# Per-batch adapter matmul with residual, then convolved-mean sigmoid gating of rows

A Trainium2 kernel in raw Bass, and a series of changes to it. Each change is traced through the code, then its result is given.

For each of 8 batches the kernel multiplies x by the transposed adapter weight in four chunks of 512 output columns, adds x, and scales each row by one plus a sigmoid of the convolved row means. The sync engine loads 32-row blocks into two `raw` buffers. The vector engine transposes them into `turned`, the scalar engine rounds them to `x_hi` or `w_hi`, and the vector engine and GpSimd form the remainders `x_lo` and `w_lo`. The tensor engine sums three products per slice into one of two PSUM sets of four banks, the vector engine adds the residual and takes masked row sums, three small matmuls with `band` do the convolution, and the scalar engine gates and stores. Every hand-over between engines is a counted semaphore, with 8 slabs per chunk and 32 per batch.

## The reference

~~~python
import numpy as np
import jax
import jax.numpy as jnp
def _softmax(x, axis=-1):
    return jax.nn.softmax(x, axis=axis)
def _gelu(x):
    return jax.nn.gelu(x, approximate=True)
def _silu(x):
    return jax.nn.silu(x)
def _sigmoid(x):
    return jax.nn.sigmoid(x)
def _layernorm(x, axis=-1, eps=1e-05):
    m = jnp.mean(x, axis=axis, keepdims=True)
    v = jnp.var(x, axis=axis, keepdims=True)
    return (x - m) / jnp.sqrt(v + eps)
def _scatter_add(tgt, idx, src, axis=0):
    return tgt.at[idx].add(src)
def _segment_sum(src, seg, n):
    return jax.ops.segment_sum(src, seg, n)
kernel_name = 'mk_cond_resid_d2_seqx_r2_a4591e'
def setup_inputs(seed: int=0):
    np.random.seed(seed)
    _w = jnp.asarray
    def _rec_inputs():
        import jax
        import jax.numpy as jnp
        _rk = jax.random.key(seed)
        x = -7.109e-05 + 0.9999 * jax.random.normal(jax.random.fold_in(_rk, 1), (8, 512, 2048), jnp.float32)
        _lenS = 512 - jax.random.randint(jax.random.fold_in(_rk, 7), (8,), 0, max(1, 512 // 4) + 1, jnp.int32)
        _lenS2 = 512 - jax.random.randint(jax.random.fold_in(_rk, 8), (8,), 0, max(1, 512 // 4) + 1, jnp.int32)
        itok_B_0_15 = jax.random.randint(jax.random.fold_in(_rk, 11), (8,), 0, 16, jnp.int32)
        itok_B_9_3973 = jax.random.randint(jax.random.fold_in(_rk, 12), (8,), 9, 1987, jnp.int32)
        return (x, itok_B_0_15, itok_B_9_3973)
    x, itok_B_0_15, itok_B_9_3973 = _rec_inputs()
    def _L0_cond_setup():
        import jax, jax.numpy as jnp
        import numpy as np
        MAX_LORAS = 16
        IN, OUT = (2048, 2048)
        B, S = (8, 1024)
        key = jax.random.key(seed)
        k1, k2, k3 = jax.random.split(key, 3)
        x = jax.random.normal(k1, (B, S, IN), dtype=jnp.float32)
        adapter_ids = jax.random.randint(k2, (B,), 0, MAX_LORAS)
        weight = jax.random.normal(k3, (MAX_LORAS, OUT, IN), dtype=jnp.float32) * 0.02
        return {'x': x, 'adapter_ids': adapter_ids, 'weight': weight}
    _L0_cond_all = _L0_cond_setup()
    _L0_cond_in = {k: v for k, v in _L0_cond_all.items() if k in ('weight',)}
    del _L0_cond_all
    def _L1_cond_setup():
        import jax, jax.numpy as jnp
        import numpy as np
        from jax import lax
        B, E, T = (32, 256, 2048)
        K = 5
        PAD = (K - 1) // 2
        key = jax.random.key(seed)
        k1, k2, k3 = jax.random.split(key, 3)
        x = jax.random.normal(k1, (B, E, T), dtype=jnp.float32)
        length = jax.random.randint(k2, (B,), 1, T + 1, dtype=jnp.int64)
        conv_w = jax.random.normal(k3, (1, 1, K), dtype=jnp.float32) * (1.0 / np.sqrt(K))
        return {'x': x, 'length': length, 'conv_w': conv_w}
    _L1_cond_all = _L1_cond_setup()
    _L1_cond_in = {k: v for k, v in _L1_cond_all.items() if k in ('conv_w',)}
    del _L1_cond_all
    return {'x': x, 'itok_B_0_15': itok_B_0_15, 'itok_B_9_3973': itok_B_9_3973, 'L0_cond_weight': _L0_cond_in['weight'], 'L1_cond_conv_w': _L1_cond_in['conv_w']}
def reference(x, itok_B_0_15, itok_B_9_3973, L0_cond_weight, L1_cond_conv_w):
    import jax
    import jax.numpy as jnp
    def _L0_cond_ref(x, adapter_ids, weight):
        import jax, jax.numpy as jnp
        import numpy as np
        MAX_LORAS = 16
        IN, OUT = (2048, 2048)
        B, S = (8, 1024)
        w = weight[adapter_ids]
        return jnp.einsum('bsi,boi->bso', x, w)
    def _L1_cond_ref(x, length, conv_w):
        import jax, jax.numpy as jnp
        import numpy as np
        from jax import lax
        B, E, T = (32, 256, 2048)
        K = 5
        PAD = (K - 1) // 2
        mask = (jnp.arange(T)[None, :] < length[:, None]).astype(x.dtype)
        denom = length.astype(x.dtype)[:, None]
        y = jnp.einsum('bet,bt->be', x, mask) / denom
        yc = lax.conv_general_dilated(y[:, None, :], conv_w, window_strides=(1,), padding=[(PAD, PAD)], dimension_numbers=('NCH', 'OIH', 'NCH'))[:, 0, :]
        gate = jax.nn.sigmoid(yc)
        return x * gate[:, :, None]
    x = x + _L0_cond_ref(x, itok_B_0_15, L0_cond_weight)
    x = x + _L1_cond_ref(x, itok_B_9_3973, L1_cond_conv_w)
    return x
_drawn_inputs = setup_inputs
def setup_inputs(seed=0):
    import zlib
    import numpy as np
    out = dict(_drawn_inputs(seed))
    spreads = {}
    factors = {'L1_cond_conv_w': 4.09}
    for name, (base, spread) in spreads.items():
        noise = np.random.default_rng([zlib.crc32(name.encode()), seed]).standard_normal(out[name].shape)
        drawn = base * np.exp(spread * noise) if base else spread * noise
        out[name] = jnp.asarray(drawn.astype(out[name].dtype))
    for name, factor in factors.items():
        out[name] = (out[name] * factor).astype(out[name].dtype)
    return out
~~~

## The kernel

This version passes the check below.

~~~python
from contextlib import ExitStack
import concourse.bass as bass
from concourse import mybir
ALU = mybir.AluOpType
ACT = mybir.ActivationFunctionType
AX_X = mybir.AxisListType.X
F32 = mybir.dt.float32
F32R = mybir.dt.float32r
BF16 = mybir.dt.bfloat16
I32 = mybir.dt.int32
P = 128
BLK = 32
QUADS = P // BLK
ROWS = 512
def lora_gate_program(nc, x, adapter_ids, lengths, weight, conv_w, out):
    B, S, D = x.shape
    ADAPTERS, OUT_DIM, _ = weight.shape
    TAPS = conv_w.shape[-1]
    PAD = (TAPS - 1) // 2
    assert S == ROWS and OUT_DIM == D and D % (QUADS * BLK) == 0
    CHUNKS = OUT_DIM // ROWS
    ST = S // P
    SLICES = D // P
    SLAB = 2
    SLABS = SLICES // SLAB
    PIECES = 2
    PSLABS = SLABS // PIECES
    PCOLS = D // QUADS // PIECES
    RB = ROWS // BLK
    SETS = 2
    OPERANDS = CHUNKS + 1
    LOAD_INC = 16 * QUADS
    x_v = x.rearrange("n (c b) (q g i) -> n q g b c i", b=BLK, q=QUADS, g=PIECES)
    w_v = weight.rearrange("a (m c b) (q g i) -> a m q g b c i", m=CHUNKS, b=BLK, q=QUADS, g=PIECES)
    res_v = x.rearrange("n (t p) (m j) -> n m p t j", p=P, m=CHUNKS)
    out_v = out.rearrange("n (t p) (m j) -> n m p t j", p=P, m=CHUNKS)
    with ExitStack() as ctx:
        def sb(name, shape, dt=F32):
            return ctx.enter_context(nc.sbuf_tensor(name, shape, dt))
        def sem(name):
            return ctx.enter_context(nc.semaphore(name))
        raw = [sb(f"raw{i}", [P, RB, PCOLS]) for i in range(2)]
        x_hi = sb("x_hi", [P, SLICES, ROWS], F32R)
        x_lo = sb("x_lo", [P, SLICES, ROWS], F32R)
        w_hi = sb("w_hi", [P, SLICES, ROWS], F32R)
        w_lo = sb("w_lo", [P, SLICES, ROWS], F32R)
        turned = [sb(f"turned{i}", [P, SLAB, ROWS]) for i in range(2)]
        x1 = sb("x1", [P, ST, D])
        column = sb("column", [P, ROWS])
        masked = [sb(f"masked{i}", [P, ROWS], BF16) for i in range(2)]
        band = sb("band", [P, 3, P])
        ids = sb("ids", [1, B], I32)
        len_i = sb("len_i", [P, B], I32)
        len_f = sb("len_f", [P, CHUNKS, B])
        len_inv = sb("len_inv", [P, B])
        taps = sb("taps", [P, TAPS])
        part = sb("part", [P, ST, CHUNKS])
        total = sb("total", [P, ST])
        mean = sb("mean", [P, ST + 2])
        gate = sb("gate", [P, ST])
        gate1 = sb("gate1", [P, ST])
        psum = ctx.enter_context(nc.psum_tensor("psum", [P, SETS, ST, ROWS], F32))
        consts_loaded = sem("consts_loaded")
        ids_loaded = sem("ids_loaded")
        raw_loaded = [sem(f"raw_loaded{i}") for i in range(2)]
        raw_turned = [sem(f"raw_turned{i}") for i in range(2)]
        x_hi_ready = sem("x_hi_ready")
        w_hi_ready = sem("w_hi_ready")
        x_lo_ready = sem("x_lo_ready")
        w_lo_ready = sem("w_lo_ready")
        slab_used = sem("slab_used")
        sums_ready = sem("sums_ready")
        set_free = [sem(f"set_free{i}") for i in range(SETS)]
        residual_loaded = [sem(f"residual_loaded{m}") for m in range(CHUNKS)]
        added = sem("added")
        summed = sem("summed")
        total_ready = sem("total_ready")
        mean_ready = sem("mean_ready")
        conv_ready = sem("conv_ready")
        gate_read = sem("gate_read")
        gate_ready = sem("gate_ready")
        scaled = sem("scaled")
        stored = [sem(f"stored{m}") for m in range(CHUNKS)]
        iota_ready = sem("iota_ready")
        band_steps = sem("band_steps")
        setup_steps = sem("setup_steps")
        block = ctx.enter_context(nc.Block())
        def x_piece(g):
            return 2 * g
        def w_piece(m, g):
            return 2 * g + 1 if m == 0 else 2 * PIECES + (m - 1) * PIECES + g
        def before(b, n):
            return OPERANDS * PIECES // 2 * b + n // 2
        @block.sync
        def _(sp):
            sp.dma_start(ids[:, :], adapter_ids.rearrange("(a n) -> a n", a=1)).then_inc(ids_loaded, 16)
            sp.wait_ge(ids_loaded, 16)
            def load(b, n, source, wait=True):
                if wait:
                    sp.wait_ge(raw_turned[n % 2], PSLABS * before(b, n))
                for q in range(QUADS):
                    sp.dma_start(raw[n % 2][BLK * q:BLK * (q + 1)], source(q)).then_inc(raw_loaded[n % 2], 16)
            def load_x(b, g, wait=True):
                load(b, x_piece(g), lambda q: x_v[bass.ds(b, 1), q, g].rearrange("n b c i -> (n b) c i"), wait)
            def load_w(b, adapter, m, g, wait=True):
                load(b, w_piece(m, g),
                     lambda q: w_v[bass.ds(adapter, 1), m, q, g].rearrange("n b c i -> (n b) c i"), wait)
            def adapter_of(b):
                return sp.value_load(ids[0:1, bass.ds(b, 1)], min_val=0, max_val=ADAPTERS - 1)
            def batch_rest(b):
                adapter = adapter_of(b)
                for g in range(PIECES):
                    load_w(b, adapter, 1, g)
                for m in range(CHUNKS):
                    sp.wait_ge(stored[m], b * 16)
                    sp.dma_start(x1[:, :, m * ROWS:(m + 1) * ROWS],
                                 res_v[bass.ds(b, 1), m].rearrange("n p t j -> (n p) t j")
                                 ).then_inc(residual_loaded[m], 16)
                for m in range(2, CHUNKS):
                    for g in range(PIECES):
                        load_w(b, adapter, m, g)
            def batch_first(b, wait_from=0):
                adapter = adapter_of(b)
                for g in range(PIECES):
                    load_x(b, g, x_piece(g) >= wait_from)
                    load_w(b, adapter, 0, g, w_piece(0, g) >= wait_from)
            batch_first(0, wait_from=2)
            with sp.Fori(0, B - 1) as b:
                batch_rest(b)
                batch_first(b + 1)
            batch_rest(B - 1)
            for m in range(CHUNKS):
                sp.wait_ge(stored[m], B * 16)
        def slab(t, k):
            return t[:, k * SLAB:(k + 1) * SLAB, :]
        @block.vector
        def _(dve):
            step = [0]
            def chain(ins, s=setup_steps):
                step[0] += 1
                ins.then_inc(s, 1)
                dve.wait_ge(s, step[0])
            dve.wait_ge(consts_loaded, 32)
            chain(nc.vector.memset(mean[:, :], 0.0))
            chain(nc.vector.tensor_copy(len_f[:, 0, :], len_i[:, :]))
            chain(nc.vector.reciprocal(len_inv[:, :], len_f[:, 0, :]))
            for m in range(1, CHUNKS):
                chain(nc.vector.tensor_scalar(len_f[:, m, :], len_f[:, 0, :], -float(m * ROWS), None, ALU.add))
            dve.wait_ge(iota_ready, 2)
            distance = turned[0][:, 0, 0:3 * P].rearrange("p (n m) -> p n m", n=3)
            term = turned[1][:, 0, 0:3 * P].rearrange("p (n m) -> p n m", n=3)
            chain(nc.vector.tensor_scalar(band[:, :, :], distance, 0.0, taps[:, 0:1], ALU.is_equal, ALU.mult))
            for j in range(1, TAPS):
                chain(nc.vector.tensor_scalar(term, distance, float(j), taps[:, j:j + 1], ALU.is_equal, ALU.mult))
                chain(nc.vector.tensor_tensor(band[:, :, :], band[:, :, :], term, ALU.add))
            def turn(b, n, t, to):
                src = raw[n % 2][:, :, t * SLAB * BLK:(t + 1) * SLAB * BLK]
                dve.wait_ge(raw_loaded[n % 2], LOAD_INC * (before(b, n) + 1))
                nc.vector.transpose(to[:, :, :].rearrange("p j (c b) -> p j c b", b=BLK),
                                    src.rearrange("p c (j a) -> p j c a", a=BLK)).then_inc(raw_turned[n % 2], 1)
            def turn_chunk(b, m):
                for k in range(SLABS):
                    done = (b * CHUNKS + m) * SLABS + k
                    dve.wait_ge(slab_used, done - SLABS + 1)
                    dve.wait_ge(w_lo_ready, done - 1)
                    if m == 1 and k == 0:
                        dve.wait_ge(x_lo_ready, (b + 1) * SLABS)
                    turn(b, w_piece(m, k // PSLABS), k % PSLABS, turned[k % 2])
            def turn_first(b, first=False):
                for k in range(SLABS):
                    done = b * CHUNKS * SLABS + k
                    if not first:
                        dve.wait_ge(slab_used, done - SLABS + 1)
                        if k == 0:
                            dve.wait_ge(w_lo_ready, done - 1)
                    if k > 0:
                        dve.wait_ge(x_lo_ready, b * SLABS + k)
                    turn(b, x_piece(k // PSLABS), k % PSLABS, turned[0])
                    if not first or k > 0:
                        dve.wait_ge(w_lo_ready, done)
                    turn(b, w_piece(0, k // PSLABS), k % PSLABS, turned[1])
                    dve.wait_ge(x_hi_ready, b * SLABS + k + 1)
                    nc.vector.tensor_tensor(slab(x_lo, k), turned[0][:, :, :], slab(x_hi, k).bitcast(F32),
                                            ALU.subtract).then_inc(x_lo_ready, 1)
            def finish_chunk(b, m):
                n = b * CHUNKS + m
                cols = slice(m * ROWS, (m + 1) * ROWS)
                dve.wait_ge(residual_loaded[m], (b + 1) * 16)
                for t in range(ST + 1):
                    if t < ST:
                        if t < ST - 1:
                            dve.wait_ge(sums_ready, n * (ST - 1) + t + 1)
                        else:
                            dve.wait_ge(slab_used, (n + 1) * SLABS)
                        nc.vector.tensor_tensor(x1[:, t, cols], psum[:, m % SETS, t, :], x1[:, t, cols],
                                                ALU.add).then_inc(set_free[m % SETS], 1)
                    if t > 0:
                        dve.wait_ge(set_free[m % SETS], (b * (CHUNKS // SETS) + m // SETS) * ST + t)
                        if t > 2:
                            dve.wait_ge(summed, n * ST + t - 2)
                        nc.vector.scalar_tensor_tensor(
                            out=masked[t % 2][:, :], in0=column[:, :], scalar=len_f[:, m, bass.ds(b, 1)],
                            in1=x1[:, t - 1, cols], op0=ALU.is_lt, op1=ALU.mult,
                            accum_out=part[:, t - 1, m:m + 1]).then_inc(summed, 1)
            def row_means(b):
                dve.wait_ge(summed, (b + 1) * CHUNKS * ST)
                nc.vector.tensor_reduce(total[:, :], part[:, :, :], AX_X, ALU.add).then_inc(total_ready, 1)
                dve.wait_ge(total_ready, b + 1)
                nc.vector.tensor_scalar(mean[:, 1:ST + 1], total[:, :], len_inv[:, bass.ds(b, 1)], None,
                                        ALU.mult).then_inc(mean_ready, 1)
            def batch_chunks(b):
                for m in range(1, CHUNKS):
                    turn_chunk(b, m)
                    finish_chunk(b, m - 1)
            turn_first(0, first=True)
            with dve.Fori(0, B - 1) as b:
                batch_chunks(b)
                turn_first(b + 1)
                finish_chunk(b, CHUNKS - 1)
                row_means(b)
            batch_chunks(B - 1)
            finish_chunk(B - 1, CHUNKS - 1)
            row_means(B - 1)
        @block.scalar
        def _(act):
            act.dma_start(len_i[:, :], lengths.rearrange("(a n) -> a n", a=1).to_broadcast([P, B])
                          ).then_inc(consts_loaded, 16)
            act.dma_start(taps[:, :], conv_w.rearrange("a b k -> (a b) k").to_broadcast([P, TAPS])
                          ).then_inc(consts_loaded, 16)
            def round_slab(b, n, t, hi, full, ready):
                act.wait_ge(raw_turned[n % 2], PSLABS * before(b, n) + t + 1)
                nc.scalar.copy(hi, full[:, :, :]).then_inc(ready, 1)
            def round_chunk(b, m):
                for k in range(SLABS):
                    round_slab(b, w_piece(m, k // PSLABS), k % PSLABS, slab(w_hi, k), turned[k % 2], w_hi_ready)
            def round_first(b):
                for k in range(SLABS):
                    round_slab(b, x_piece(k // PSLABS), k % PSLABS, slab(x_hi, k), turned[0], x_hi_ready)
                    round_slab(b, w_piece(0, k // PSLABS), k % PSLABS, slab(w_hi, k), turned[1], w_hi_ready)
            def store(b, m):
                act.wait_ge(scaled, b * CHUNKS + m + 1)
                act.dma_start(out_v[bass.ds(b, 1), m].rearrange("n p t j -> (n p) t j"),
                              x1[:, :, m * ROWS:(m + 1) * ROWS]).then_inc(stored[m], 16)
            def gate_and_store(b):
                act.wait_ge(conv_ready, b + 1)
                nc.scalar.activation(gate[:, :], psum[:, 1, 0, 0:ST], ACT.Sigmoid).then_inc(gate_read, 1)
                act.wait_ge(gate_read, b + 1)
                nc.scalar.add(gate1[:, :], gate[:, :], 1.0).then_inc(gate_ready, 1)
                act.wait_ge(gate_ready, b + 1)
                for m in range(CHUNKS):
                    cols = slice(m * ROWS, (m + 1) * ROWS)
                    for t in range(ST):
                        last = nc.scalar.mul(x1[:, t, cols], x1[:, t, cols], gate1[:, t:t + 1])
                    last.then_inc(scaled, 1)
                    if m > 0:
                        store(b, m - 1)
                store(b, CHUNKS - 1)
            round_first(0)
            with act.Fori(0, B - 1) as b:
                for m in range(1, CHUNKS):
                    round_chunk(b, m)
                round_first(b + 1)
                gate_and_store(b)
            for m in range(1, CHUNKS):
                round_chunk(B - 1, m)
            gate_and_store(B - 1)
        @block.gpsimd
        def _(pool):
            for n, shift in enumerate((0, -P, P)):
                last = nc.gpsimd.iota(turned[0][:, 0, n * P:(n + 1) * P], pattern=[[-1, P]], base=shift + PAD,
                                      channel_multiplier=1, allow_small_or_imprecise_dtypes=True)
            last.then_inc(iota_ready, 1)
            nc.gpsimd.iota(column[:, :], pattern=[[1, ROWS]], base=0, channel_multiplier=0,
                           allow_small_or_imprecise_dtypes=True).then_inc(iota_ready, 1)
            def split_chunk(b, m):
                for k in range(SLABS):
                    pool.wait_ge(w_hi_ready, (b * CHUNKS + m) * SLABS + k + 1)
                    full = turned[1 if m == 0 else k % 2]
                    nc.gpsimd.tensor_tensor(slab(w_lo, k), full[:, :, :], slab(w_hi, k).bitcast(F32),
                                            ALU.subtract).then_inc(w_lo_ready, 1)
            with pool.Fori(0, B) as b:
                for m in range(CHUNKS):
                    split_chunk(b, m)
        @block.tensor
        def _(pe):
            def multiply_slab(b, m, k):
                pe.wait_ge(w_lo_ready, (b * CHUNKS + m) * SLABS + k + 1)
                if m == 0:
                    pe.wait_ge(x_lo_ready, b * SLABS + k + 1)
                for s in range(k * SLAB, (k + 1) * SLAB):
                    for t in range(ST):
                        acc = psum[:, m % SETS, t, :]
                        rows = slice(t * P, (t + 1) * P)
                        last_slice = s == SLICES - 1
                        nc.tensor.matmul(acc, x_hi[:, s, rows], w_hi[:, s, :], start=(s == 0), stop=False)
                        nc.tensor.matmul(acc, x_hi[:, s, rows], w_lo[:, s, :], start=False, stop=False)
                        mm = nc.tensor.matmul(acc, x_lo[:, s, rows], w_hi[:, s, :], start=False, stop=last_slice)
                        if last_slice and t < ST - 1:
                            mm.then_inc(sums_ready, 1)
                mm.then_inc(slab_used, 1)
            def convolve(b):
                acc = psum[:, 1, 0, 0:ST]
                pe.wait_ge(mean_ready, b + 1)
                nc.tensor.matmul(acc, band[:, 0, :], mean[:, 1:ST + 1], start=True, stop=False)
                nc.tensor.matmul(acc, band[:, 1, :], mean[:, 0:ST], start=False, stop=False)
                nc.tensor.matmul(acc, band[:, 2, :], mean[:, 2:ST + 2], start=False, stop=True).then_inc(conv_ready, 1)
            def chunk(b, m, conv_of=None):
                pe.wait_ge(set_free[m % SETS], (b * (CHUNKS // SETS) + m // SETS) * ST)
                if m == 1:
                    pe.wait_ge(gate_ready, b)
                for k in range(SLABS):
                    multiply_slab(b, m, k)
                    if conv_of is not None and k == 1:
                        convolve(conv_of)
            chunk(0, 0)
            with pe.Fori(0, B - 1) as b:
                for m in range(1, CHUNKS):
                    chunk(b, m)
                chunk(b + 1, 0, conv_of=b)
            for m in range(1, CHUNKS):
                chunk(B - 1, m)
            convolve(B - 1)
def kernel(x, itok_B_0_15, itok_B_9_3973, L0_cond_weight, L1_cond_conv_w):
    import numpy as np
    import concourse.bacc as bacc
    from concourse.bass_utils import run_bass_kernel_spmd
    arrays = {
        "x": np.ascontiguousarray(x),
        "adapter_ids": np.ascontiguousarray(itok_B_0_15),
        "lengths": np.ascontiguousarray(itok_B_9_3973),
        "weight": np.ascontiguousarray(L0_cond_weight),
        "conv_w": np.ascontiguousarray(L1_cond_conv_w),
    }
    nc = bacc.Bacc("TRN2", target_bir_lowering=False, num_devices=1)
    aps = {name: nc.dram_tensor(name, a.shape, mybir.dt.from_np(a.dtype), kind="ExternalInput").ap()
           for name, a in arrays.items()}
    out = nc.dram_tensor("out", arrays["x"].shape, F32, kind="ExternalOutput").ap()
    lora_gate_program(nc, aps["x"], aps["adapter_ids"], aps["lengths"], aps["weight"], aps["conv_w"], out)
    r = run_bass_kernel_spmd(nc, [arrays], core_ids=[0])
    return r.results[0]["out"]
~~~

## The check

Each version is built for the chip and then run in the instruction-level simulator with its race detector on. The run must end, and the outputs must be finite and agree with the reference within bounds. A version can fail by a data race (a PSUM bank conflict among them), a semaphore race, a deadlock, NaN or inf, wrong values, a read of memory that it has not written, or a refusal by the build. The simulator fills memory that was never written with NaN and refuses most reads of bytes that still belong to an earlier tile.

## Change 1, to the kernel above

~~~diff
--- before.py
+++ after.py
@@ -63,6 +63,7 @@
         consts_loaded = sem("consts_loaded")
         ids_loaded = sem("ids_loaded")
         raw_loaded = [sem(f"raw_loaded{i}") for i in range(2)]
+        half_loaded = [sem(f"half_loaded{i}") for i in range(2)]
         raw_turned = [sem(f"raw_turned{i}") for i in range(2)]
         x_hi_ready = sem("x_hi_ready")
         w_hi_ready = sem("w_hi_ready")
@@ -94,41 +95,50 @@
         @block.sync
         def _(sp):
             sp.dma_start(ids[:, :], adapter_ids.rearrange("(a n) -> a n", a=1)).then_inc(ids_loaded, 16)
-            sp.wait_ge(ids_loaded, 16)
-            def load(b, n, source, wait=True):
-                if wait:
+            def load(b, n, source, half=None, empty=False):
+                if not empty:
                     sp.wait_ge(raw_turned[n % 2], PSLABS * before(b, n))
+                cols = slice(0, PCOLS) if half is None else slice(half * PCOLS // 2, (half + 1) * PCOLS // 2)
+                arrived = half_loaded if half == 0 else raw_loaded
                 for q in range(QUADS):
-                    sp.dma_start(raw[n % 2][BLK * q:BLK * (q + 1)], source(q)).then_inc(raw_loaded[n % 2], 16)
-            def load_x(b, g, wait=True):
-                load(b, x_piece(g), lambda q: x_v[bass.ds(b, 1), q, g].rearrange("n b c i -> (n b) c i"), wait)
-            def load_w(b, adapter, m, g, wait=True):
-                load(b, w_piece(m, g),
-                     lambda q: w_v[bass.ds(adapter, 1), m, q, g].rearrange("n b c i -> (n b) c i"), wait)
+                    sp.dma_start(raw[n % 2][BLK * q:BLK * (q + 1), :, cols],
+                                 source(q)[:, :, :, cols].rearrange("n b c i -> (n b) c i")
+                                 ).then_inc(arrived[n % 2], 16)
+            def load_x(b, g, **how):
+                load(b, x_piece(g), lambda q: x_v[bass.ds(b, 1), q, g], **how)
+            def load_w(b, adapter, m, g, **how):
+                load(b, w_piece(m, g), lambda q: w_v[bass.ds(adapter, 1), m, q, g], **how)
             def adapter_of(b):
                 return sp.value_load(ids[0:1, bass.ds(b, 1)], min_val=0, max_val=ADAPTERS - 1)
-            def batch_rest(b):
-                adapter = adapter_of(b)
-                for g in range(PIECES):
-                    load_w(b, adapter, 1, g)
+            def chunks(b, adapter, ms):
+                for m in ms:
+                    for g in range(PIECES):
+                        load_w(b, adapter, m, g)
+            def start_batch(b, first=False):
+                if first:
+                    load_x(b, 0, half=0, empty=True)
+                    sp.wait_ge(ids_loaded, 16)
+                    adapter = adapter_of(b)
+                    load_w(b, adapter, 0, 0, half=0, empty=True)
+                    load_x(b, 0, half=1, empty=True)
+                    load_w(b, adapter, 0, 0, half=1, empty=True)
+                else:
+                    adapter = adapter_of(b)
+                for g in range(first, PIECES):
+                    load_x(b, g)
+                    load_w(b, adapter, 0, g)
+                chunks(b, adapter, [1])
                 for m in range(CHUNKS):
-                    sp.wait_ge(stored[m], b * 16)
+                    if not first:
+                        sp.wait_ge(stored[m], b * 16)
                     sp.dma_start(x1[:, :, m * ROWS:(m + 1) * ROWS],
                                  res_v[bass.ds(b, 1), m].rearrange("n p t j -> (n p) t j")
                                  ).then_inc(residual_loaded[m], 16)
-                for m in range(2, CHUNKS):
-                    for g in range(PIECES):
-                        load_w(b, adapter, m, g)
-            def batch_first(b, wait_from=0):
-                adapter = adapter_of(b)
-                for g in range(PIECES):
-                    load_x(b, g, x_piece(g) >= wait_from)
-                    load_w(b, adapter, 0, g, w_piece(0, g) >= wait_from)
-            batch_first(0, wait_from=2)
+            start_batch(0, first=True)
             with sp.Fori(0, B - 1) as b:
-                batch_rest(b)
-                batch_first(b + 1)
-            batch_rest(B - 1)
+                chunks(b, adapter_of(b), range(2, CHUNKS))
+                start_batch(b + 1)
+            chunks(B - 1, adapter_of(B - 1), range(2, CHUNKS))
             for m in range(CHUNKS):
                 sp.wait_ge(stored[m], B * 16)
         def slab(t, k):
@@ -153,9 +163,12 @@
             for j in range(1, TAPS):
                 chain(nc.vector.tensor_scalar(term, distance, float(j), taps[:, j:j + 1], ALU.is_equal, ALU.mult))
                 chain(nc.vector.tensor_tensor(band[:, :, :], band[:, :, :], term, ALU.add))
-            def turn(b, n, t, to):
+            def turn(b, n, t, to, halved=False):
                 src = raw[n % 2][:, :, t * SLAB * BLK:(t + 1) * SLAB * BLK]
-                dve.wait_ge(raw_loaded[n % 2], LOAD_INC * (before(b, n) + 1))
+                if halved and t < PSLABS // 2:
+                    dve.wait_ge(half_loaded[n % 2], LOAD_INC)
+                else:
+                    dve.wait_ge(raw_loaded[n % 2], LOAD_INC * (before(b, n) + 1))
                 nc.vector.transpose(to[:, :, :].rearrange("p j (c b) -> p j c b", b=BLK),
                                     src.rearrange("p c (j a) -> p j c a", a=BLK)).then_inc(raw_turned[n % 2], 1)
             def turn_chunk(b, m):
@@ -175,10 +188,10 @@
                             dve.wait_ge(w_lo_ready, done - 1)
                     if k > 0:
                         dve.wait_ge(x_lo_ready, b * SLABS + k)
-                    turn(b, x_piece(k // PSLABS), k % PSLABS, turned[0])
+                    turn(b, x_piece(k // PSLABS), k % PSLABS, turned[0], first and k < PSLABS)
                     if not first or k > 0:
                         dve.wait_ge(w_lo_ready, done)
-                    turn(b, w_piece(0, k // PSLABS), k % PSLABS, turned[1])
+                    turn(b, w_piece(0, k // PSLABS), k % PSLABS, turned[1], first and k < PSLABS)
                     dve.wait_ge(x_hi_ready, b * SLABS + k + 1)
                     nc.vector.tensor_tensor(slab(x_lo, k), turned[0][:, :, :], slab(x_hi, k).bitcast(F32),
                                             ALU.subtract).then_inc(x_lo_ready, 1)
~~~

The change splits the first x and weight pieces of batch 0 into column halves, counts the first halves on half_loaded, and regroups the loads into start_batch and chunks. Two things are to be checked: whether each turn of a halved piece waits for the DMAs that fill its columns of raw, and whether the regrouped loads keep the order and the raw_turned and stored counts the other engines rely on.

`PCOLS` is 256, so half 0 fills columns 0 to 127 of `raw` and half 1 columns 128 to 255. A turn with index t reads 64 columns from 64t, so t = 0 and 1 lie in half 0, and t = 2 and 3 in half 1. The first two wait for `half_loaded[n % 2]` at 64, which only the four half-0 DMAs of that buffer raise, by 16 each. The other two wait for `raw_loaded[n % 2]` at 64, raised by the four half-1 DMAs. The next piece is issued only after `raw_turned` reaches 4, so its 64 cannot mix in, and its own turns wait for 128.

The load sequence is x and weight pieces of chunk 0, chunk 1, residuals, then chunks 2 and 3, for every batch. `start_batch(b + 1)` holds the residual loads until `stored[m]` is 16(b + 1), the stores of batch b. Batch 0 leaves out a wait for 0. The halves go into empty buffers, and every later load keeps `PSLABS * before(b, n)`. The `x` half needs no adapter id, and `adapter_of` runs after `ids_loaded`.

Verdict: it passes the check.

Result: the version passed the check.

## Change 2, on top of change 1

~~~diff
--- before.py
+++ after.py
@@ -300,8 +300,8 @@
                 pe.wait_ge(w_lo_ready, (b * CHUNKS + m) * SLABS + k + 1)
                 if m == 0:
                     pe.wait_ge(x_lo_ready, b * SLABS + k + 1)
-                for s in range(k * SLAB, (k + 1) * SLAB):
-                    for t in range(ST):
+                for t in range(ST):
+                    for s in range(k * SLAB, (k + 1) * SLAB):
                         acc = psum[:, m % SETS, t, :]
                         rows = slice(t * P, (t + 1) * P)
                         last_slice = s == SLICES - 1
@@ -317,20 +317,23 @@
                 nc.tensor.matmul(acc, band[:, 0, :], mean[:, 1:ST + 1], start=True, stop=False)
                 nc.tensor.matmul(acc, band[:, 1, :], mean[:, 0:ST], start=False, stop=False)
                 nc.tensor.matmul(acc, band[:, 2, :], mean[:, 2:ST + 2], start=False, stop=True).then_inc(conv_ready, 1)
-            def chunk(b, m, conv_of=None):
-                pe.wait_ge(set_free[m % SETS], (b * (CHUNKS // SETS) + m // SETS) * ST)
-                if m == 1:
-                    pe.wait_ge(gate_ready, b)
+            def chunk(b, m, first=False, conv_of=None):
+                if not first:
+                    pe.wait_ge(set_free[m % SETS], (b * (CHUNKS // SETS) + m // SETS) * ST)
+                    if m == 1:
+                        pe.wait_ge(gate_ready, b)
                 for k in range(SLABS):
                     multiply_slab(b, m, k)
-                    if conv_of is not None and k == 1:
+                    if conv_of is not None and k == SLABS // 2:
                         convolve(conv_of)
-            chunk(0, 0)
+            for m in range(SETS):
+                chunk(0, m, first=True)
             with pe.Fori(0, B - 1) as b:
-                for m in range(1, CHUNKS):
+                for m in range(SETS, CHUNKS):
                     chunk(b, m)
                 chunk(b + 1, 0, conv_of=b)
-            for m in range(1, CHUNKS):
+                chunk(b + 1, 1)
+            for m in range(SETS, CHUNKS):
                 chunk(B - 1, m)
             convolve(B - 1)
 def kernel(x, itok_B_0_15, itok_B_9_3973, L0_cond_weight, L1_cond_conv_w):
~~~

The change makes row tiles the outer loop of multiply_slab, runs chunks 0 and 1 of batch 0 ahead of the tensor engine's loop, and issues convolve after slab SLABS // 2. Two things are to be checked: whether sums_ready and slab_used still follow the matmuls they stand for, and whether convolve gets mean_ready and psum set 1 without depending on work queued behind it.

Slab 7 holds slices 14 and 15. Under the new nesting tile t runs six matmuls, and the sixth, for slice 15, raises `sums_ready` when t is 0, 1 or 2. No later matmul of the chunk writes that bank, and the increments come in the order of t that `finish_chunk` counts. `mm` ends as the sixth matmul of tile 3, the last of the slab's 24, and matmuls finish in program order, so `slab_used` stands for all of them.

`convolve(b)` now sits after slab 4 of `chunk(b + 1, 0)`, which writes set 0. For `mean_ready` b + 1 the vector engine runs `turn_first(b + 1)`, `finish_chunk(b, 3)` and `row_means(b)`; these ask for `slab_used` up to 32(b + 1) and `sums_ready` up to 12b + 12, both supplied by `chunk(b, 3)`. Set 1 was read before `summed` reached 16(b + 1). `chunk(b + 1, 1)`, behind the convolution, waits for `set_free[1]` 8(b + 1) and `gate_ready` b + 1, which follows the Sigmoid's read. The peeled chunks skip waits for 0. Nothing queued behind `convolve` feeds it.

Verdict: it passes the check.

Result: the version passed the check.

## Change 3, on top of change 2

~~~diff
--- before.py
+++ after.py
@@ -188,10 +188,10 @@
                             dve.wait_ge(w_lo_ready, done - 1)
                     if k > 0:
                         dve.wait_ge(x_lo_ready, b * SLABS + k)
-                    turn(b, x_piece(k // PSLABS), k % PSLABS, turned[0], first and k < PSLABS)
+                    turn(b, x_piece(k // PSLABS), k % PSLABS, turned[0])
                     if not first or k > 0:
                         dve.wait_ge(w_lo_ready, done)
-                    turn(b, w_piece(0, k // PSLABS), k % PSLABS, turned[1], first and k < PSLABS)
+                    turn(b, w_piece(0, k // PSLABS), k % PSLABS, turned[1])
                     dve.wait_ge(x_hi_ready, b * SLABS + k + 1)
                     nc.vector.tensor_tensor(slab(x_lo, k), turned[0][:, :, :], slab(x_hi, k).bitcast(F32),
                                             ALU.subtract).then_inc(x_lo_ready, 1)
~~~

The change drops the halved argument from both calls of turn in turn_first, so every turn waits on raw_loaded, while the loads still count first halves on half_loaded. Two things are to be checked: whether the raw_loaded wait covers every DMA that wrote the columns of raw being transposed, and whether raw_loaded reaches LOAD_INC * (before(b, n) + 1) for the two pieces loaded in halves.

The turns with t = 0 and 1 read columns 0 to 127 of `raw`, written by the half-0 DMAs, while their wait is `raw_loaded[n % 2]` at 64, raised by the half-1 DMAs. Both halves are issued from the sync engine, half 0 first for each buffer. Each DMA has 32 rows as its slowest dimension on both sides, so it runs on all 16 DMA engines. The Trainium skill, on the page "DMA: Bandwidth & Descriptors", states that an engine's semaphore increment is a strongly ordered write, landing only after every earlier write from that engine. A count of 64 means that all 16 engines posted for all four half-1 DMAs, so the earlier half-0 bytes from every engine have landed. The turns with t = 2 and 3 read columns counted directly.

`before(0, 0)` and `before(0, 1)` are 0, so both waits are for `LOAD_INC`, 64. Four half-1 DMAs at 16 give exactly that, and `empty=True` lets them issue before any turn. The second pieces bring 128, as their turns ask. With `halved` left False, no wait on `half_loaded` is issued.

Verdict: it passes the check.

Result: the version passed the check.
